# Gated graph layers, then batch-normalised graph convolutions with an exactness fallback

A Trainium2 kernel in Tile, and a series of changes to it. Each change is traced through the code, then its result is given.

`exact_path` runs two `Stream` objects, one over even and one over odd batches, through L = 4 gated layers; `half_step` interleaves the split and aggregation of one stream with the gates of the other. Adjacency rows sit in 18 `row` slots, Pool casts them into `half` tiles, transposing DMAs on SP fill `adjT`, and a store to `adjT_d` keeps the result for the convolution phase. Features are split into F32R high and low parts, TensorE accumulates both in PSUM, and ScalarE and VectorE evaluate the gates and norms. `look` records the largest low half-word of each adjacency row in one column of `low`; `worst` reduces all 128 columns into `flag_i`, and `general_path` runs only when that flag is above zero. Semaphores are generated from the recorded reads and writes of each tile, and each tag's slots are reused as earlier tiles are released.

## The inputs

The reference program's inputs, by name, type and shape:

~~~text
x: float32 [16, 1024, 128]
adj: float32 [16, 1024, 1024]
nodemask: float32 [16, 1024]
L0_gnn_weight: float32 [4, 128, 128]
L0_gnn_w_ih: float32 [4, 384, 128]
L0_gnn_w_hh: float32 [4, 384, 128]
L0_gnn_b_ih: float32 [4, 384]
L0_gnn_b_hh: float32 [4, 384]
L1_gnn_W: float32 [4, 128, 128]
L1_gnn_b: float32 [4, 128]
L1_gnn_gamma: float32 [4, 128]
L1_gnn_beta: float32 [4, 128]
~~~

## The kernel

This version passes the check below.

~~~python
from contextlib import ExitStack
import concourse.bass as bass
import concourse.tile as tile
from concourse import mybir
from concourse.masks import make_identity
from concourse._compat import with_exitstack
F32 = mybir.dt.float32
F32R = mybir.dt.float32r
BF16 = mybir.dt.bfloat16
U16 = mybir.dt.uint16
I32 = mybir.dt.int32
AF = mybir.ActivationFunctionType
ALU = mybir.AluOpType
AX = mybir.AxisListType
P = 128
HALF = 512
EPS = 1e-5
@with_exitstack
def general_path(
    ctx: ExitStack,
    tc: tile.TileContext,
    x: bass.AP,
    adj: bass.AP,
    nodemask: bass.AP,
    g_weight: bass.AP,
    g_w_ih: bass.AP,
    g_w_hh: bass.AP,
    g_b_ih: bass.AP,
    g_b_hh: bass.AP,
    c_w: bass.AP,
    c_b: bass.AP,
    c_gamma: bass.AP,
    c_beta: bass.AP,
    out: bass.AP,
):
    nc = tc.nc
    B, N, C = x.shape
    L = g_weight.shape[0]
    NB = N // P
    NH = N // HALF
    BH = HALF // P
    assert C == P
    const = ctx.enter_context(tc.tile_pool(name="const", bufs=1))
    adjp = ctx.enter_context(tc.tile_pool(name="adjp", bufs=10))
    work = ctx.enter_context(tc.tile_pool(name="work", bufs=2))
    small = ctx.enter_context(tc.tile_pool(name="small", bufs=2))
    dram = ctx.enter_context(tc.tile_pool(name="dram", bufs=1, space=bass.MemoryType.DRAM))
    ps_m = ctx.enter_context(tc.tile_pool(name="ps_m", bufs=1, space=bass.MemoryType.PSUM))
    ps_t = ctx.enter_context(tc.tile_pool(name="ps_t", bufs=2, space=bass.MemoryType.PSUM))
    def acc(tag, name):
        return ps_m.tile([P, HALF], F32, tag=tag, name=name)
    def tmp(name):
        return ps_t.tile([P, HALF], F32, tag="tmp", name=name)
    adjT_d = [dram.tile([N, N], F32, tag=f"adjT{b}", name=f"adjT_d{b}") for b in range(B)]
    xmid_d = [dram.tile([N, C], F32, tag=f"xmid{b}", name=f"xmid_d{b}") for b in range(B)]
    def load_x(b):
        xt = work.tile([P, NB, C], F32, tag="x", name=f"x{b}")
        nc.sync.dma_start(xt, x[b].rearrange("(k p) c -> p k c", p=P))
        return xt
    def load_rows(src, name):
        ts = []
        for j in range(NB):
            t = adjp.tile([P, N], F32, tag="adj", name=f"{name}_{j}")
            nc.sync.dma_start(t, src[j * P : (j + 1) * P, :])
            ts.append(t)
        return ts
    ident = const.tile([P, P], F32, tag="ident", name="ident")
    make_identity(nc, ident)
    eps_t = const.tile([P, 1], F32, tag="eps", name="eps_t")
    nc.vector.memset(eps_t, EPS)
    x0 = load_x(0)
    w_g = const.tile([P, L, C], F32, tag="w_g", name="w_g")
    nc.sync.dma_start(w_g, g_weight.rearrange("l c d -> c l d"))
    w_c = const.tile([P, L, C], F32, tag="w_c", name="w_c")
    w_ihT = const.tile([P, L, 3 * C], F32, tag="w_ihT", name="w_ihT")
    w_hhT = const.tile([P, L, 3 * C], F32, tag="w_hhT", name="w_hhT")
    maskT = const.tile([P, B * NB], F32, tag="maskT", name="maskT")
    NV = 2 * 3 * L + 3 * L
    vecs = const.tile([P, NV], F32, tag="vecs", name="vecs")
    brz = const.tile([P, 3 * L], F32, tag="brz", name="brz")
    with tc.tile_pool(name="prep", bufs=2) as prep:
        for src, dst in ((g_w_hh, w_hhT), (g_w_ih, w_ihT)):
            for i in range(L):
                wn = prep.tile([P, 3, C], F32, tag="wn", name="wn")
                nc.scalar.dma_start(wn, src[i].rearrange("(g p) c -> p g c", p=P))
                pt = tmp("pt_w")
                for g in range(3):
                    nc.tensor.transpose(pt[:, g * P : (g + 1) * P], wn[:, g, :], ident)
                nc.vector.tensor_copy(dst[:, i, :], pt[:, : 3 * P])
        vn = prep.tile([NV, C], F32, tag="vn", name="vn")
        r0 = 0
        for src in (g_b_ih, g_b_hh):
            nc.scalar.dma_start(vn[r0 : r0 + 3 * L, :], src.rearrange("l (g c) -> (l g) c", c=C))
            r0 += 3 * L
        for src in (c_b, c_gamma, c_beta):
            nc.scalar.dma_start(vn[r0 : r0 + L, :], src)
            r0 += L
        pt = tmp("pt_v")
        nc.tensor.transpose(pt[:, :NV], vn, ident[:NV, :NV])
        nc.vector.tensor_copy(vecs, pt[:, :NV])
        nc.vector.tensor_add(brz, vecs[:, : 3 * L], vecs[:, 3 * L : 6 * L])
        mn = prep.tile([P, P], F32, tag="mn", name="mn")
        nc.scalar.dma_start(mn, nodemask.rearrange("b (k p) -> (b k) p", p=P))
        pt = tmp("pt_m")
        nc.tensor.transpose(pt[:, :P], mn, ident)
        nc.vector.tensor_copy(maskT, pt[:, : B * NB])
    nc.scalar.dma_start(w_c, c_w.rearrange("l c d -> c l d"))
    def b_in(i):
        return vecs[:, 3 * i + 2 : 3 * i + 3]
    def b_hn(i):
        return vecs[:, 3 * L + 3 * i + 2 : 3 * L + 3 * i + 3]
    def cvec(kind, i):
        o = 6 * L + kind * L + i
        return vecs[:, o : o + 1]
    feat_pool = ctx.enter_context(tc.tile_pool(name="feat", bufs=1))
    feat = [feat_pool.tile([P, N], F32, tag=f"f{b}", name=f"feat{b}") for b in range(B)]
    def norm_transposed(xt, name):
        stats = small.tile([P, NB, 6], F32, tag="ln_st", name=f"st_{name}")
        mv = small.tile([P, NB, 2], F32, tag="ln_mv", name=f"mv_{name}")
        for k in range(NB):
            nc.vector.bn_stats(stats[:, k, :], xt[:, k, :])
            nc.vector.bn_aggr(mv[:, k, :], stats[:, k, :])
        rs = small.tile([P, NB], F32, tag="ln_rs", name=f"rs_{name}")
        nc.scalar.activation(rs, mv[:, :, 1], AF.Sqrt, bias=eps_t)
        nc.vector.reciprocal(rs, rs)
        y = work.tile([P, NB, C], F32, tag="y", name=f"y_{name}", bufs=1)
        hT = work.tile([P, N], F32, tag="h", name=f"h_{name}", bufs=4)
        for hf in range(NH):
            pt = tmp(f"pt_{name}_{hf}")
            for q in range(BH):
                k = hf * BH + q
                nc.vector.tensor_scalar(
                    y[:, k, :], xt[:, k, :], mv[:, k, 0:1], rs[:, k : k + 1], ALU.subtract, ALU.mult
                )
                nc.tensor.transpose(pt[:, q * P : (q + 1) * P], y[:, k, :], ident)
            nc.scalar.activation(hT[:, hf * HALF : (hf + 1) * HALF], pt, AF.Relu)
        return hT
    def features_times(w, hT, hw, g, name):
        pt = tmp(f"hw_{name}_{g}")
        for q in range(BH):
            j = g * BH + q
            nc.tensor.matmul(pt[:, q * P : (q + 1) * P], hT[:, j * P : (j + 1) * P], w, start=True, stop=True)
        nc.vector.tensor_copy(hw[:, g * HALF : (g + 1) * HALF], pt)
    def aggregate(pm, hw, rows, g):
        for q in range(BH):
            j = g * BH + q
            for hf in range(NH):
                nc.tensor.matmul(
                    pm[hf],
                    hw[:, j * P : (j + 1) * P],
                    rows[j][:, hf * HALF : (hf + 1) * HALF],
                    start=(j == 0),
                    stop=(j == NB - 1),
                )
    def transpose_rows(b, rows, m):
        t = work.tile([P, N], F32, tag="adjT", name=f"adjT{b}_{m}", bufs=NB)
        for hf in range(NH):
            pt = tmp(f"pt_adj{b}_{m}_{hf}")
            for q in range(BH):
                nc.tensor.transpose(
                    pt[:, q * P : (q + 1) * P], rows[hf * BH + q][:, m * P : (m + 1) * P], ident
                )
            nc.scalar.copy(t[:, hf * HALF : (hf + 1) * HALF], pt)
        nc.scalar.dma_start(adjT_d[b][m * P : (m + 1) * P, :], t)
        return t
    def gru_layer(b, i, hT, rows, rowsT):
        nm = f"{b}_{i}"
        hw = work.tile([P, N], F32, tag="hw", name=f"ghw{nm}")
        pm = [acc(f"m{hf}", f"pm{nm}_{hf}") for hf in range(NH)]
        for g in range(NH):
            features_times(w_g[:, i, :], hT, hw, g, f"g{nm}")
            if i > 0:
                upto = -(-NB * ((i - 1) * NH + g + 1) // ((L - 1) * NH))
                while len(rowsT) < upto:
                    rowsT.append(transpose_rows(b, rows, len(rowsT)))
            aggregate(pm, hw, rows, g)
        new = work.tile([P, N], F32, tag="h", name=f"h{nm}", bufs=4)
        for hf in range(NH):
            cols = slice(hf * HALF, (hf + 1) * HALF)
            hin = hT[:, cols]
            m = work.tile([P, HALF], F32, tag="m", name=f"m{nm}_{hf}")
            nc.scalar.copy(m, pm[hf])
            pr, pz, phn, pxn = (acc(t, f"{t}{nm}_{hf}") for t in ("g_r", "g_z", "g_hn", "g_xn"))
            def part(po, wT, g, rhs, start, stop):
                nc.tensor.matmul(po, wT[:, i, g * C : (g + 1) * C], rhs, start=start, stop=stop)
            part(pr, w_hhT, 0, hin, True, False)
            part(pz, w_hhT, 1, hin, True, False)
            part(phn, w_hhT, 2, hin, True, True)
            part(pr, w_ihT, 0, m, False, True)
            part(pxn, w_ihT, 2, m, True, True)
            part(pz, w_ihT, 1, m, False, True)
            r = work.tile([P, HALF], F32, tag="r", name=f"r{nm}_{hf}")
            z = work.tile([P, HALF], F32, tag="z", name=f"z{nm}_{hf}")
            nc.scalar.activation(r, pr, AF.Sigmoid, bias=brz[:, 3 * i : 3 * i + 1])
            nc.vector.scalar_tensor_tensor(r, phn, b_hn(i), r, ALU.add, ALU.mult)
            nc.vector.tensor_add(r, pxn, r)
            nc.scalar.activation(z, pz, AF.Sigmoid, bias=brz[:, 3 * i + 1 : 3 * i + 2])
            nc.scalar.activation(r, r, AF.Tanh, bias=b_in(i))
            ho = new[:, cols]
            nc.vector.tensor_sub(ho, hin, r)
            nc.vector.tensor_mul(ho, ho, z)
            nc.vector.tensor_add(ho, ho, r)
        return new
    def conv_layer(b, i, hT, rows, stats, tags):
        hw = work.tile([P, N], F32, tag="hw", name=f"chw{b}_{i}")
        pm = [acc(t, f"pc{b}_{i}_{t}") for t in tags]
        for g in range(NH):
            features_times(w_c[:, i, :], hT, hw, g, f"c{b}_{i}")
        for g in range(NH):
            aggregate(pm, hw, rows, g)
        for hf in range(NH):
            dst = feat[b][:, hf * HALF : (hf + 1) * HALF]
            nc.scalar.activation(dst, pm[hf], AF.Relu, bias=cvec(0, i))
            nc.vector.bn_stats(stats[:, b * NH + hf, :], dst)
    def tail_norm(b, xt, hT):
        for hf in range(NH):
            pt = tmp(f"pt_x{b}_{hf}")
            for q in range(BH):
                k = hf * BH + q
                nc.tensor.transpose(pt[:, q * P : (q + 1) * P], hT[:, k * P : (k + 1) * P], ident)
            for q in range(BH):
                k = hf * BH + q
                nc.vector.scalar_tensor_tensor(
                    xt[:, k, :],
                    pt[:, q * P : (q + 1) * P],
                    maskT[:, b * NB + k : b * NB + k + 1],
                    xt[:, k, :],
                    ALU.mult,
                    ALU.add,
                )
        nc.gpsimd.dma_start(xmid_d[b].rearrange("(k p) c -> p k c", p=P), xt)
        return norm_transposed(xt, f"mid{b}")
    stats = small.tile([P, B * NH, 6], F32, tag="bn_st", name="stats0")
    xt = x0
    hT = norm_transposed(xt, "in0")
    behind = None
    for b in range(B):
        rows = load_rows(adj[b], f"adj{b}")
        rowsT = []
        hT = gru_layer(b, 0, hT, rows, rowsT)
        if behind is not None:
            conv_layer(b - 1, 0, *behind, stats, ("m0", "m1"))
        hT = gru_layer(b, 1, hT, rows, rowsT)
        if b + 1 < B:
            xt_next = load_x(b + 1)
            hT_next = norm_transposed(xt_next, f"in{b + 1}")
        for i in range(2, L):
            hT = gru_layer(b, i, hT, rows, rowsT)
        cT = tail_norm(b, xt, hT)
        behind = (cT, rowsT)
        if b + 1 < B:
            xt, hT = xt_next, hT_next
    conv_layer(B - 1, 0, *behind, stats, ("m0", "m1"))
    def affine(i, stats):
        mv = small.tile([P, 2], F32, tag="bn_mv", name=f"bn_mv{i}")
        nc.vector.bn_aggr(mv, stats.rearrange("p k s -> p (k s)"))
        sc = small.tile([P, 1], F32, tag="bn_sc", name=f"bn_sc{i}")
        sh = small.tile([P, 1], F32, tag="bn_sh", name=f"bn_sh{i}")
        nc.scalar.activation(sc, mv[:, 1:2], AF.Sqrt, bias=eps_t)
        nc.vector.reciprocal(sc, sc)
        nc.vector.tensor_mul(sc, sc, cvec(1, i))
        nc.vector.tensor_mul(sh, mv[:, 0:1], sc)
        nc.vector.tensor_sub(sh, cvec(2, i), sh)
        return sc, sh
    def normalized(b, i, sc, sh):
        hT = work.tile([P, N], F32, tag="h", name=f"bn{b}_{i}", bufs=4)
        nc.scalar.activation(hT, feat[b], AF.Identity, bias=sh, scale=sc)
        return hT
    sc, sh = affine(0, stats)
    for i in range(1, L):
        stats = small.tile([P, B * NH, 6], F32, tag="bn_st", name=f"stats{i}")
        for b in range(B):
            rows = load_rows(adjT_d[b], f"adjTl{b}_{i}")
            hT = normalized(b, i, sc, sh)
            conv_layer(b, i, hT, rows, stats, ("m0", "m1") if b % 2 == 0 else ("g_r", "g_z"))
        sc, sh = affine(i, stats)
    for b in range(B):
        xt = work.tile([P, NB, C], F32, tag="x", name=f"xo{b}")
        nc.sync.dma_start(xt, xmid_d[b].rearrange("(k p) c -> p k c", p=P))
        hT = normalized(b, L, sc, sh)
        for hf in range(NH):
            pt = tmp(f"pt_o{b}_{hf}")
            for q in range(BH):
                k = hf * BH + q
                nc.tensor.transpose(pt[:, q * P : (q + 1) * P], hT[:, k * P : (k + 1) * P], ident)
            xh = xt[:, hf * BH : (hf + 1) * BH, :].rearrange("p k c -> p (k c)")
            nc.vector.tensor_add(xh, pt, xh)
        nc.gpsimd.dma_start(out[b].rearrange("(k p) c -> p k c", p=P), xt)
@with_exitstack
def exact_path(
    ctx: ExitStack,
    tc: tile.TileContext,
    flag_i,
    x: bass.AP,
    adj: bass.AP,
    nodemask: bass.AP,
    g_weight: bass.AP,
    g_w_ih: bass.AP,
    g_w_hh: bass.AP,
    g_b_ih: bass.AP,
    g_b_hh: bass.AP,
    c_w: bass.AP,
    c_b: bass.AP,
    c_gamma: bass.AP,
    c_beta: bass.AP,
    out: bass.AP,
):
    nc = tc.nc
    B, N, C = x.shape
    L = g_weight.shape[0]
    NB = N // P
    NH = N // HALF
    BH = HALF // P
    assert C == P
    const = ctx.enter_context(tc.tile_pool(name="const", bufs=1))
    small = ctx.enter_context(tc.tile_pool(name="small", bufs=2))
    dram = ctx.enter_context(tc.tile_pool(name="dram", bufs=1, space=bass.MemoryType.DRAM))
    ps_m = ctx.enter_context(tc.tile_pool(name="ps_m", bufs=1, space=bass.MemoryType.PSUM))
    ps_t = ctx.enter_context(tc.tile_pool(name="ps_t", bufs=2, space=bass.MemoryType.PSUM))
    def acc(tag, name):
        return ps_m.tile([P, HALF], F32, tag=tag, name=name)
    def tmp(name):
        return ps_t.tile([P, HALF], F32, tag="tmp", name=name)
    adjT_d = [dram.tile([P, NB, N], BF16, tag=f"adjT{b}", name=f"adjT_d{b}") for b in range(B)]
    xmid_d = [dram.tile([N, C], F32, tag=f"xmid{b}", name=f"xmid_d{b}") for b in range(B)]
    hmid_d = [dram.tile([P, N], F32, tag=f"hmid{b}", name=f"hmid_d{b}") for b in range(B)]
    ident = const.tile([P, P], F32, tag="ident", name="ident")
    make_identity(nc, ident)
    eps_t = const.tile([P, 1], F32, tag="eps", name="eps_t")
    nc.vector.memset(eps_t, EPS)
    ones = const.tile([P, 1], F32, tag="ones", name="ones")
    nc.vector.memset(ones, 1.0)
    low = const.tile([P, B * NB], F32, tag="low", name="low")
    w_c = const.tile([P, L, C], F32, tag="w_c", name="w_c")
    w_mT = const.tile([P, L, 3 * C], F32, tag="w_mT", name="w_mT")
    w_hhT = const.tile([P, L, 3 * C], F32, tag="w_hhT", name="w_hhT")
    maskT = const.tile([P, B * NB], F32, tag="maskT", name="maskT")
    NV = 2 * 3 * L + 3 * L
    vecs = const.tile([P, NV], F32, tag="vecs", name="vecs")
    brz = const.tile([P, 3 * L], F32, tag="brz", name="brz")
    def b_in(i):
        return vecs[:, 3 * i + 2 : 3 * i + 3]
    def b_hn(i):
        return vecs[:, 3 * L + 3 * i + 2 : 3 * L + 3 * i + 3]
    def cvec(kind, i):
        o = 6 * L + kind * L + i
        return vecs[:, o : o + 1]
    def load_weights(prep):
        w_g = prep.tile([P, L, C], F32, tag="w_g", name="w_g", bufs=1)
        nc.sync.dma_start(w_g, g_weight.rearrange("l c d -> c l d"))
        for src in (g_w_hh, g_w_ih):
            for i in range(L):
                wn = prep.tile([P, 3, C], F32, tag="wn", name="wn")
                nc.scalar.dma_start(wn, src[i].rearrange("(g p) c -> p g c", p=P))
                pt = tmp("pt_w")
                for g in range(3):
                    nc.tensor.transpose(pt[:, g * P : (g + 1) * P], wn[:, g, :], ident)
                if src is g_w_hh:
                    nc.vector.tensor_copy(w_hhT[:, i, :], pt[:, : 3 * P])
                    continue
                w_ihT = prep.tile([P, 3 * C], F32, tag="w_ihT", name="w_ihT", bufs=1)
                nc.vector.tensor_copy(w_ihT, pt[:, : 3 * P])
                pg = tmp("pt_g")
                nc.tensor.transpose(pg[:, :P], w_g[:, i, :], ident)
                w_gT = prep.tile([P, P], F32, tag="w_gT", name="w_gT", bufs=1)
                nc.vector.tensor_copy(w_gT, pg[:, :P])
                pw = tmp("pt_wm")
                nc.tensor.matmul(pw[:, : 3 * P], w_gT, w_ihT, start=True, stop=True)
                nc.vector.tensor_copy(w_mT[:, i, :], pw[:, : 3 * P])
        vn = prep.tile([NV, C], F32, tag="vn", name="vn", bufs=1)
        r0 = 0
        for src in (g_b_ih, g_b_hh):
            nc.scalar.dma_start(vn[r0 : r0 + 3 * L, :], src.rearrange("l (g c) -> (l g) c", c=C))
            r0 += 3 * L
        for src in (c_b, c_gamma, c_beta):
            nc.scalar.dma_start(vn[r0 : r0 + L, :], src)
            r0 += L
        pt = tmp("pt_v")
        nc.tensor.transpose(pt[:, :NV], vn, ident[:NV, :NV])
        nc.vector.tensor_copy(vecs, pt[:, :NV])
        nc.vector.tensor_add(brz, vecs[:, : 3 * L], vecs[:, 3 * L : 6 * L])
        mn = prep.tile([P, P], F32, tag="mn", name="mn", bufs=1)
        nc.scalar.dma_start(mn, nodemask.rearrange("b (k p) -> (b k) p", p=P))
        pt = tmp("pt_m")
        nc.tensor.transpose(pt[:, :P], mn, ident)
        nc.vector.tensor_copy(maskT, pt[:, : B * NB])
        nc.scalar.dma_start(w_c, c_w.rearrange("l c d -> c l d"))
    def features_times(work, w, hT, hw, g, name):
        pt = tmp(f"hw_{name}_{g}")
        for q in range(BH):
            j = g * BH + q
            src = hT[:, j * P : (j + 1) * P]
            if w is None:
                nc.tensor.transpose(pt[:, q * P : (q + 1) * P], src, ident)
            else:
                nc.tensor.matmul(pt[:, q * P : (q + 1) * P], src, w, start=True, stop=True)
        cols = slice(g * HALF, (g + 1) * HALF)
        nc.scalar.copy(hw[0][:, cols], pt)
        nc.vector.tensor_sub(hw[1][:, cols], pt, hw[0][:, cols].bitcast(F32))
    def aggregate(pm, hw, rows, g):
        for q in range(BH):
            j = g * BH + q
            for s in range(2):
                for hf in range(NH):
                    nc.tensor.matmul(
                        pm[hf],
                        hw[s][:, j * P : (j + 1) * P],
                        rows[j][:, hf * HALF : (hf + 1) * HALF],
                        start=(j == 0 and s == 0),
                        stop=(j == NB - 1 and s == 1),
                    )
    with ExitStack() as st:
        rowp = st.enter_context(tc.tile_pool(name="rowp", bufs=18))
        work = st.enter_context(tc.tile_pool(name="work", bufs=2))
        rawd = st.enter_context(tc.tile_pool(name="rawd", bufs=2, space=bass.MemoryType.DRAM))
        def load_x(b):
            xt = work.tile([P, NB, C], F32, tag="x", name=f"x{b}", bufs=4)
            nc.scalar.dma_start(xt, x[b].rearrange("(k p) c -> p k c", p=P))
            return xt
        cast, raws = {}, {}
        def load_rows_first(b):
            ts = []
            for j in range(NB):
                f = work.tile([P, N], F32, tag="h", name=f"first{b}_{j}", bufs=7)
                nc.sync.dma_start(f, adj[b][j * P : (j + 1) * P, :])
                t = rowp.tile([P, N], F32R, tag="row", name=f"row{b}_{j}")
                if j % 2 == 0:
                    nc.scalar.copy(t, f)
                else:
                    nc.gpsimd.tensor_copy(t, f)
                look(b, f, j)
                ts.append(t)
            transpose_rows(b, ts)
            return ts
        def copy_rows(b):
            raws[b] = rawd.tile([N, N], F32, tag="raw", name=f"raw{b}")
            with tc.issue_after(cast[b - 2].ins):
                for j in range(NB):
                    nc.gpsimd.dma_start(raws[b][j * P : (j + 1) * P, :], adj[b][j * P : (j + 1) * P, :])
        def load_rows(b):
            ts = []
            for j in range(NB):
                t = rowp.tile([P, N], F32R, tag="row", name=f"row{b}_{j}")
                nc.sync.dma_start(t.bitcast(F32), raws[b][j * P : (j + 1) * P, :])
                ts.append(t)
            transpose_rows(b, ts)
            return ts
        def look(b, row, j):
            lows = row.bitcast(U16).rearrange("p (n t) -> p n t", t=2)[:, :, 0]
            k = b * NB + j
            nc.vector.tensor_reduce(low[:, k : k + 1], lows, axis=AX.X, op=ALU.max)
        def transpose_rows(b, rows):
            adjT = work.tile([P, NB, N], BF16, tag="adjT", name=f"adjT{b}", bufs=1)
            for j in range(NB):
                t = work.tile([P, N], BF16, tag="half", name=f"half{b}_{j}", bufs=4)
                cast[b] = nc.gpsimd.tensor_copy(t, rows[j].bitcast(F32))
                nc.sync.dma_start_transpose(adjT[:, :, j * P : (j + 1) * P], t)
            nc.gpsimd.dma_start(adjT_d[b], adjT)
        def norm(xt, y, name):
            stats = small.tile([P, NB, 6], F32, tag="ln_st", name=f"st_{name}")
            mv = small.tile([P, NB, 2], F32, tag="ln_mv", name=f"mv_{name}")
            for k in range(NB):
                nc.vector.bn_stats(stats[:, k, :], xt[:, k, :])
                nc.vector.bn_aggr(mv[:, k, :], stats[:, k, :])
            rs = small.tile([P, NB], F32, tag="ln_rs", name=f"rs_{name}")
            nc.scalar.activation(rs, mv[:, :, 1], AF.Sqrt, bias=eps_t)
            nc.vector.reciprocal(rs, rs)
            ms = small.tile([P, NB], F32, tag="ln_ms", name=f"ms_{name}")
            nc.vector.scalar_tensor_tensor(ms, mv[:, :, 0], -1.0, rs, ALU.mult, ALU.mult)
            for k in range(NB):
                nc.scalar.activation(
                    y[:, k * P : (k + 1) * P], xt[:, k, :], AF.Relu, bias=ms[:, k : k + 1], scale=rs[:, k : k + 1]
                )
        def turn(y, name):
            hT = work.tile([P, N], F32, tag="h", name=f"h_{name}", bufs=7)
            for hf in range(NH):
                pt = tmp(f"pt_{name}_{hf}")
                for q in range(BH):
                    k = hf * BH + q
                    nc.tensor.transpose(pt[:, q * P : (q + 1) * P], y[:, k * P : (k + 1) * P], ident)
                nc.scalar.copy(hT[:, hf * HALF : (hf + 1) * HALF], pt)
            return hT
        def tail_norm(b, xt, hT):
            for hf in range(NH):
                pt = tmp(f"pt_x{b}_{hf}")
                for q in range(BH):
                    k = hf * BH + q
                    nc.tensor.transpose(pt[:, q * P : (q + 1) * P], hT[:, k * P : (k + 1) * P], ident)
                for q in range(BH):
                    k = hf * BH + q
                    nc.vector.scalar_tensor_tensor(
                        xt[:, k, :],
                        pt[:, q * P : (q + 1) * P],
                        maskT[:, b * NB + k : b * NB + k + 1],
                        xt[:, k, :],
                        ALU.mult,
                        ALU.add,
                    )
            y = work.tile([P, N], F32, tag="h", name=f"y_mid{b}", bufs=7)
            norm(xt, y, f"mid{b}")
            nc.scalar.dma_start(xmid_d[b].rearrange("(k p) c -> p k c", p=P), xt)
            return b, y
        def tail_turn(b, y):
            nc.scalar.dma_start(hmid_d[b], turn(y, f"mid{b}"))
        class Stream:
            def __init__(self, first):
                self.b, self.i, self.tag = first, 0, "AB"[first % 2]
                self.done = None
                self.prepare(first, first_x[first])
                self.prepare_turn()
                self.take(load_rows_first)
                self.looks = NB
            def prepare(self, b, xt):
                y = work.tile([P, N], F32, tag=f"y{self.tag}", name=f"y_in{b}", bufs=1)
                norm(xt, y, f"in{b}")
                self.ready = b, xt, y
            def prepare_turn(self):
                b, xt, y = self.ready
                self.ready = xt, y, turn(y, f"in{b}")
            def take(self, load=load_rows):
                self.xt, self.y, self.hT = self.ready
                self.rows = load(self.b)
                self.looks = 0
                if self.b + 2 < B:
                    copy_rows(self.b + 2)
            def split_step(self):
                nm = f"{self.b}_{self.i}"
                self.hw = [
                    work.tile([P, N], F32R, tag=f"hw{self.tag}{s}", name=f"ghw{s}_{nm}", bufs=1) for s in range(2)
                ]
                for g in range(NH):
                    if self.i > 0:
                        features_times(work, None, self.hT, self.hw, g, f"g{nm}")
                        continue
                    hi, lo, y = (t[:, g * HALF : (g + 1) * HALF] for t in (*self.hw, self.y))
                    nc.scalar.copy(hi, y)
                    nc.vector.tensor_sub(lo, y, hi.bitcast(F32))
            def agg_step(self, g):
                if g == 0:
                    self.pm = [acc(f"m{hf}", f"pm{self.b}_{self.i}_{hf}") for hf in range(NH)]
                aggregate(self.pm, self.hw, self.rows, g)
                if g == NH - 1:
                    self.m = []
                    for hf in range(NH):
                        m = work.tile([P, HALF], F32, tag="m", name=f"m{self.b}_{self.i}_{hf}", bufs=4)
                        nc.scalar.copy(m, self.pm[hf])
                        self.m.append(m)
            def gate_step(self, hf):
                i, nm = self.i, f"{self.b}_{self.i}_{hf}"
                if hf == 0:
                    self.new = work.tile([P, N], F32, tag="h", name=f"h{nm}", bufs=7)
                cols = slice(hf * HALF, (hf + 1) * HALF)
                hin, m = self.hT[:, cols], self.m[hf]
                pr, pz, phn, pxn = (acc(t, f"{t}{nm}") for t in ("g_r", "g_z", "g_hn", "g_xn"))
                def part(po, wT, g, rhs, start, stop):
                    nc.tensor.matmul(po, wT[:, i, g * C : (g + 1) * C], rhs, start=start, stop=stop)
                part(pr, w_hhT, 0, hin, True, False)
                part(pr, w_mT, 0, m, False, True)
                part(phn, w_hhT, 2, hin, True, True)
                part(pxn, w_mT, 2, m, True, True)
                part(pz, w_hhT, 1, hin, True, False)
                part(pz, w_mT, 1, m, False, True)
                r = work.tile([P, HALF], F32, tag="r", name=f"r{nm}")
                z = work.tile([P, HALF], F32, tag="z", name=f"z{nm}")
                nc.scalar.activation(r, pr, AF.Sigmoid, bias=brz[:, 3 * i : 3 * i + 1])
                nc.vector.scalar_tensor_tensor(r, phn, b_hn(i), r, ALU.add, ALU.mult)
                nc.vector.tensor_add(r, pxn, r)
                nc.scalar.activation(r, r, AF.Tanh, bias=b_in(i))
                nc.scalar.activation(z, pz, AF.Sigmoid, bias=brz[:, 3 * i + 1 : 3 * i + 2])
                ho = self.new[:, cols]
                nc.vector.tensor_sub(ho, hin, r)
                nc.vector.tensor_mul(ho, ho, z)
                last = nc.vector.tensor_add(ho, ho, r)
                if i == 0:
                    self.seen = last
                if hf == NH - 1:
                    self.hT = self.new
                    self.i += 1
            def behind(self):
                if self.done:
                    tail_turn(*self.done)
                    self.done = None
            def ahead(self):
                if self.b + 2 >= B:
                    return
                if self.i == 1:
                    self.next_x = load_x(self.b + 2)
                if self.i == 2:
                    self.prepare(self.b + 2, self.next_x)
                if self.i == 3:
                    self.prepare_turn()
            def finish(self):
                if self.i == L:
                    self.done = tail_norm(self.b, self.xt, self.hT)
                    self.b, self.i = self.b + 2, 0
                    if self.b < B:
                        self.take()
            def look_on(self):
                if self.i == 0 or self.looks == NB:
                    return
                with tc.issue_after(self.seen.ins):
                    for _ in range(3):
                        if self.looks < NB:
                            look(self.b, self.rows[self.looks], self.looks)
                            self.looks += 1
        first_x = [load_x(b) for b in range(2)]
        with tc.tile_pool(name="prep", bufs=3) as prep:
            load_weights(prep)
        sa, sb = Stream(0), Stream(1)
        def half_step(one, two, first=False):
            if one.i > 0:
                one.split_step()
            if not first:
                two.gate_step(0)
                two.gate_step(1)
            if one.i == 0:
                one.split_step()
            one.agg_step(0)
            one.behind()
            if not first:
                two.ahead()
            one.look_on()
            one.agg_step(1)
            if not first:
                two.finish()
        for s in range(B // 2 * L):
            half_step(sa, sb, s == 0)
            half_step(sb, sa)
        sb.gate_step(0)
        sa.behind()
        sb.gate_step(1)
        sb.finish()
        sb.behind()
    worst = small.tile([P, 1], F32, tag="worst", name="worst")
    nc.vector.tensor_reduce(worst, low, axis=AX.X, op=ALU.max)
    pt = tmp("pt_flag")
    nc.tensor.matmul(pt[:1, :1], worst, ones, start=True, stop=True)
    nc.vector.tensor_copy(flag_i, pt[:1, :1])
    feat_pool = ctx.enter_context(tc.tile_pool(name="feat", bufs=1))
    adjp = ctx.enter_context(tc.tile_pool(name="adjp", bufs=12))
    work = ctx.enter_context(tc.tile_pool(name="work2", bufs=2))
    feat = [feat_pool.tile([P, N], F32, tag=f"f{b}", name=f"feat{b}") for b in range(B)]
    def load_adjT(b, i):
        ts = []
        for j in range(NB):
            t = adjp.tile([P, N], BF16, tag="packed", name=f"packed{b}_{i}_{j}")
            nc.sync.dma_start(t, adjT_d[b][:, j, :])
            r = adjp.tile([P, N], F32R, tag="wide", name=f"wide{b}_{i}_{j}")
            if j % 3 == 1:
                nc.scalar.copy(r, t)
            else:
                nc.vector.tensor_copy(r, t)
            ts.append(r)
        return ts
    def affine(i, stats):
        mv = small.tile([P, 2], F32, tag="bn_mv", name=f"bn_mv{i}")
        nc.vector.bn_aggr(mv, stats.rearrange("p k s -> p (k s)"))
        sc = small.tile([P, 1], F32, tag="bn_sc", name=f"bn_sc{i}")
        sh = small.tile([P, 1], F32, tag="bn_sh", name=f"bn_sh{i}")
        nc.scalar.activation(sc, mv[:, 1:2], AF.Sqrt, bias=eps_t)
        nc.vector.reciprocal(sc, sc)
        nc.vector.tensor_mul(sc, sc, cvec(1, i))
        nc.vector.tensor_mul(sh, mv[:, 0:1], sc)
        nc.vector.tensor_sub(sh, cvec(2, i), sh)
        return sc, sh
    def conv_input(b, i, aff):
        hT = work.tile([P, N], F32, tag="h", name=f"bn{b}_{i}")
        if i == 0:
            nc.sync.dma_start(hT, hmid_d[b])
        else:
            nc.scalar.activation(hT, feat[b], AF.Identity, bias=aff[1], scale=aff[0])
        return hT
    def conv_hw(b, i, hT):
        hw = [work.tile([P, N], F32R, tag=f"hw{s}", name=f"chw{s}_{b}_{i}") for s in range(2)]
        for g in range(NH):
            features_times(work, w_c[:, i, :], hT, hw, g, f"c{b}_{i}")
        return hw
    def conv_out(b, i, hw, rows, stats):
        pm = [acc(t, f"pc{b}_{i}_{t}") for t in (("m0", "m1") if b % 2 == 0 else ("g_r", "g_z"))]
        for g in range(NH):
            aggregate(pm, hw, rows, g)
        for hf in range(NH):
            dst = feat[b][:, hf * HALF : (hf + 1) * HALF]
            nc.scalar.activation(dst, pm[hf], AF.Relu, bias=cvec(0, i))
            nc.vector.bn_stats(stats[:, b * NH + hf, :], dst)
    aff = None
    for i in range(L):
        stats = small.tile([P, B * NH, 6], F32, tag="bn_st", name=f"stats{i}")
        hw = conv_hw(0, i, conv_input(0, i, aff))
        for b in range(B):
            rows = load_adjT(b, i)
            hw_next = conv_hw(b + 1, i, conv_input(b + 1, i, aff)) if b + 1 < B else None
            conv_out(b, i, hw, rows, stats)
            hw = hw_next
        aff = affine(i, stats)
    for b in range(B):
        xt = work.tile([P, NB, C], F32, tag="x", name=f"xo{b}", bufs=4)
        nc.sync.dma_start(xt, xmid_d[b].rearrange("(k p) c -> p k c", p=P))
        hT = conv_input(b, L, aff)
        for hf in range(NH):
            pt = tmp(f"pt_o{b}_{hf}")
            for q in range(BH):
                k = hf * BH + q
                nc.tensor.transpose(pt[:, q * P : (q + 1) * P], hT[:, k * P : (k + 1) * P], ident)
            xh = xt[:, hf * BH : (hf + 1) * BH, :].rearrange("p k c -> p (k c)")
            nc.vector.tensor_add(xh, pt, xh)
        nc.gpsimd.dma_start(out[b].rearrange("(k p) c -> p k c", p=P), xt)
@with_exitstack
def kernel_body(ctx: ExitStack, tc: tile.TileContext, *args):
    nc = tc.nc
    flagp = ctx.enter_context(tc.tile_pool(name="flagp", bufs=1))
    flag_i = flagp.tile([1, 1], I32, tag="flag", name="flag_i")
    exact_path(tc, flag_i, *args)
    inexact = nc.values_load(flag_i, min_val=0, max_val=1 << 24)
    with tc.If(inexact > 0):
        general_path(tc, *args)
_INS = [
    "x",
    "adj",
    "nodemask",
    "L0_gnn_weight",
    "L0_gnn_w_ih",
    "L0_gnn_w_hh",
    "L0_gnn_b_ih",
    "L0_gnn_b_hh",
    "L1_gnn_W",
    "L1_gnn_b",
    "L1_gnn_gamma",
    "L1_gnn_beta",
]
_OUTS = [((16, 1024, 128), "float32")]
def kernel(**inputs):
    import numpy as _np
    import concourse.bacc as _bacc
    import concourse.tile as _tile
    from concourse import mybir as _mybir
    from concourse.bass_utils import run_bass_kernel_spmd as _run
    nc = _bacc.Bacc("TRN2", target_bir_lowering=False, num_devices=1)
    arrays, args = {}, []
    for name in _INS:
        a = _np.ascontiguousarray(inputs[name])
        arrays[f"in_{name}_dram"] = a
        args.append(nc.dram_tensor(f"in_{name}_dram", a.shape, _mybir.dt.from_np(a.dtype), kind="ExternalInput").ap())
    for i, (shape, dtype) in enumerate(_OUTS):
        dt = _mybir.dt.from_np(_np.dtype(dtype))
        args.append(nc.dram_tensor(f"out_{i}_dram", shape, dt, kind="ExternalOutput").ap())
    with _tile.TileContext(nc) as tc:
        kernel_body(tc, *args)
    r = _run(nc, [arrays], core_ids=[0])
    got = tuple(r.results[0][f"out_{i}_dram"] for i in range(len(_OUTS)))
    return got[0]
~~~

## The check

Each version is built for the chip and then run in the instruction-level simulator with its race detector on. The run must end, and the outputs must be finite and agree with the reference within bounds. A version can fail by a data race (a PSUM bank conflict among them), a semaphore race, a deadlock, NaN or inf, wrong values, a read of memory that it has not written, or a refusal by the build. The simulator fills memory that was never written with NaN and refuses most reads of bytes that still belong to an earlier tile. Tile gives a tile its slot at its first write; tiles of one tag take their slots in the order in which the code first writes them, while other ready work may be reordered; a deadlock over slots is found when the kernel is built.

## Change 1, to the kernel above

~~~diff
--- before.py
+++ after.py
@@ -413,11 +413,11 @@
         rowp = st.enter_context(tc.tile_pool(name="rowp", bufs=18))
         work = st.enter_context(tc.tile_pool(name="work", bufs=2))
         rawd = st.enter_context(tc.tile_pool(name="rawd", bufs=2, space=bass.MemoryType.DRAM))
-        def load_x(b):
+        def load_x(b, eng):
             xt = work.tile([P, NB, C], F32, tag="x", name=f"x{b}", bufs=4)
-            nc.scalar.dma_start(xt, x[b].rearrange("(k p) c -> p k c", p=P))
+            eng.dma_start(xt, x[b].rearrange("(k p) c -> p k c", p=P))
             return xt
-        cast, raws = {}, {}
+        raws = {}
         def load_rows_first(b):
             ts = []
             for j in range(NB):
@@ -430,32 +430,26 @@
                     nc.gpsimd.tensor_copy(t, f)
                 look(b, f, j)
                 ts.append(t)
-            transpose_rows(b, ts)
             return ts
         def copy_rows(b):
             raws[b] = rawd.tile([N, N], F32, tag="raw", name=f"raw{b}")
-            with tc.issue_after(cast[b - 2].ins):
-                for j in range(NB):
-                    nc.gpsimd.dma_start(raws[b][j * P : (j + 1) * P, :], adj[b][j * P : (j + 1) * P, :])
+            for j in range(NB):
+                nc.gpsimd.dma_start(raws[b][j * P : (j + 1) * P, :], adj[b][j * P : (j + 1) * P, :])
         def load_rows(b):
             ts = []
             for j in range(NB):
                 t = rowp.tile([P, N], F32R, tag="row", name=f"row{b}_{j}")
                 nc.sync.dma_start(t.bitcast(F32), raws[b][j * P : (j + 1) * P, :])
                 ts.append(t)
-            transpose_rows(b, ts)
             return ts
         def look(b, row, j):
             lows = row.bitcast(U16).rearrange("p (n t) -> p n t", t=2)[:, :, 0]
             k = b * NB + j
             nc.vector.tensor_reduce(low[:, k : k + 1], lows, axis=AX.X, op=ALU.max)
-        def transpose_rows(b, rows):
-            adjT = work.tile([P, NB, N], BF16, tag="adjT", name=f"adjT{b}", bufs=1)
-            for j in range(NB):
-                t = work.tile([P, N], BF16, tag="half", name=f"half{b}_{j}", bufs=4)
-                cast[b] = nc.gpsimd.tensor_copy(t, rows[j].bitcast(F32))
-                nc.sync.dma_start_transpose(adjT[:, :, j * P : (j + 1) * P], t)
-            nc.gpsimd.dma_start(adjT_d[b], adjT)
+        def transpose_rows(b, row, j, adjT):
+            t = work.tile([P, N], BF16, tag="half", name=f"half{b}_{j}", bufs=4)
+            nc.gpsimd.tensor_copy(t, row.bitcast(F32))
+            nc.sync.dma_start_transpose(adjT[:, :, j * P : (j + 1) * P], t)
         def norm(xt, y, name):
             stats = small.tile([P, NB, 6], F32, tag="ln_st", name=f"st_{name}")
             mv = small.tile([P, NB, 2], F32, tag="ln_mv", name=f"mv_{name}")
@@ -496,12 +490,12 @@
                         ALU.mult,
                         ALU.add,
                     )
+            nc.gpsimd.dma_start(xmid_d[b].rearrange("(k p) c -> p k c", p=P), xt)
             y = work.tile([P, N], F32, tag="h", name=f"y_mid{b}", bufs=7)
             norm(xt, y, f"mid{b}")
-            nc.scalar.dma_start(xmid_d[b].rearrange("(k p) c -> p k c", p=P), xt)
             return b, y
         def tail_turn(b, y):
-            nc.scalar.dma_start(hmid_d[b], turn(y, f"mid{b}"))
+            nc.gpsimd.dma_start(hmid_d[b], turn(y, f"mid{b}"))
         class Stream:
             def __init__(self, first):
                 self.b, self.i, self.tag = first, 0, "AB"[first % 2]
@@ -510,7 +504,8 @@
                 self.prepare_turn()
                 self.take(load_rows_first)
                 self.looks = NB
-            def prepare(self, b, xt):
+            def prepare(self, b, xt=None):
+                xt = xt or load_x(b)
                 y = work.tile([P, N], F32, tag=f"y{self.tag}", name=f"y_in{b}", bufs=1)
                 norm(xt, y, f"in{b}")
                 self.ready = b, xt, y
@@ -521,8 +516,6 @@
                 self.xt, self.y, self.hT = self.ready
                 self.rows = load(self.b)
                 self.looks = 0
-                if self.b + 2 < B:
-                    copy_rows(self.b + 2)
             def split_step(self):
                 nm = f"{self.b}_{self.i}"
                 self.hw = [
@@ -584,7 +577,7 @@
                 if self.b + 2 >= B:
                     return
                 if self.i == 1:
-                    self.next_x = load_x(self.b + 2)
+                    self.next_x = load_x(self.b + 2, nc.gpsimd)
                 if self.i == 2:
                     self.prepare(self.b + 2, self.next_x)
                 if self.i == 3:
@@ -596,14 +589,20 @@
                     if self.b < B:
                         self.take()
             def look_on(self):
-                if self.i == 0 or self.looks == NB:
+                if self.i == 0:
                     return
+                if self.i == 1:
+                    if self.b + 2 < B:
+                        copy_rows(self.b + 2)
+                    adjT = work.tile([P, NB, N], BF16, tag="adjT", name=f"adjT{self.b}", bufs=1)
+                    for j in range(NB):
+                        transpose_rows(self.b, self.rows[j], j, adjT)
+                    nc.gpsimd.dma_start(adjT_d[self.b], adjT)
                 with tc.issue_after(self.seen.ins):
-                    for _ in range(3):
-                        if self.looks < NB:
-                            look(self.b, self.rows[self.looks], self.looks)
-                            self.looks += 1
-        first_x = [load_x(b) for b in range(2)]
+                    while self.looks < min(3 * self.i, NB):
+                        look(self.b, self.rows[self.looks], self.looks)
+                        self.looks += 1
+        first_x = [load_x(b, nc.sync) for b in range(2)]
         with tc.tile_pool(name="prep", bufs=3) as prep:
             load_weights(prep)
         sa, sb = Stream(0), Stream(1)
@@ -623,14 +622,15 @@
             one.agg_step(1)
             if not first:
                 two.finish()
-        for s in range(B // 2 * L):
-            half_step(sa, sb, s == 0)
-            half_step(sb, sa)
-        sb.gate_step(0)
-        sa.behind()
-        sb.gate_step(1)
-        sb.finish()
-        sb.behind()
+        with tc.manual_schedule(engines={mybir.EngineType.Pool, mybir.EngineType.SP}):
+            for s in range(B // 2 * L):
+                half_step(sa, sb, s == 0)
+                half_step(sb, sa)
+            sb.gate_step(0)
+            sa.behind()
+            sb.gate_step(1)
+            sb.finish()
+            sb.behind()
     worst = small.tile([P, 1], F32, tag="worst", name="worst")
     nc.vector.tensor_reduce(worst, low, axis=AX.X, op=ALU.max)
     pt = tmp("pt_flag")
~~~

The change moves the adjacency casts, transposes and `copy_rows` from `take` into `look_on` at layer 1, moves several DMAs to other queues, and wraps the main loop in `tc.manual_schedule` for Pool and SP. Two things are to be checked: whether the printed Pool and SP orders let every `half`, `adjT` and `row` slot come free, and whether `raws` is filled before `load_rows` reads it.

On Pool, one `look_on` at `self.i == 1` prints eight `copy_rows` DMAs (none for batches 14 and 15), eight casts into `half`, then the `adjT_d` store; on SP it prints eight transposes. Cast j, for j ≥ 4, needs the slot read by transpose j−4, which needs cast j−4 and the `adjT` slot. The previous `adjT` had all its transposes and its store printed in an earlier `look_on`. `load_rows` finds 16 of 18 `row` slots in use, so its third load waits for the stream's old rows, whose casts, looks and last `agg_step` are already printed. Every wait points backwards, so both fixed orders advance.

`copy_rows(self.b + 2)` fills `raws[b]` at layer 1, and `load_rows` reads that same DRAM tile in `take`, once `i` has reached L. The SP loads therefore wait for the Pool DMAs' completion semaphores, the order that the Trainium skill's page "DMA: Bandwidth & Descriptors" requires. The eight loads of `raws[2]` are printed before `raws[4]` is filled.

Verdict: it passes the check.

Result: the version passed the check.

## Change 2, to the kernel above

~~~diff
--- before.py
+++ after.py
@@ -415,7 +415,7 @@
         rawd = st.enter_context(tc.tile_pool(name="rawd", bufs=2, space=bass.MemoryType.DRAM))
         def load_x(b):
             xt = work.tile([P, NB, C], F32, tag="x", name=f"x{b}", bufs=4)
-            nc.scalar.dma_start(xt, x[b].rearrange("(k p) c -> p k c", p=P))
+            nc.sync.dma_start(xt, x[b].rearrange("(k p) c -> p k c", p=P))
             return xt
         cast, raws = {}, {}
         def load_rows_first(b):
@@ -496,12 +496,12 @@
                         ALU.mult,
                         ALU.add,
                     )
+            nc.gpsimd.dma_start(xmid_d[b].rearrange("(k p) c -> p k c", p=P), xt)
             y = work.tile([P, N], F32, tag="h", name=f"y_mid{b}", bufs=7)
             norm(xt, y, f"mid{b}")
-            nc.scalar.dma_start(xmid_d[b].rearrange("(k p) c -> p k c", p=P), xt)
             return b, y
         def tail_turn(b, y):
-            nc.scalar.dma_start(hmid_d[b], turn(y, f"mid{b}"))
+            nc.gpsimd.dma_start(hmid_d[b], turn(y, f"mid{b}"))
         class Stream:
             def __init__(self, first):
                 self.b, self.i, self.tag = first, 0, "AB"[first % 2]
@@ -510,7 +510,8 @@
                 self.prepare_turn()
                 self.take(load_rows_first)
                 self.looks = NB
-            def prepare(self, b, xt):
+            def prepare(self, b, xt=None):
+                xt = xt or load_x(b)
                 y = work.tile([P, N], F32, tag=f"y{self.tag}", name=f"y_in{b}", bufs=1)
                 norm(xt, y, f"in{b}")
                 self.ready = b, xt, y
@@ -570,66 +571,51 @@
                 ho = self.new[:, cols]
                 nc.vector.tensor_sub(ho, hin, r)
                 nc.vector.tensor_mul(ho, ho, z)
-                last = nc.vector.tensor_add(ho, ho, r)
-                if i == 0:
-                    self.seen = last
+                nc.vector.tensor_add(ho, ho, r)
                 if hf == NH - 1:
                     self.hT = self.new
                     self.i += 1
-            def behind(self):
-                if self.done:
-                    tail_turn(*self.done)
-                    self.done = None
-            def ahead(self):
-                if self.b + 2 >= B:
-                    return
-                if self.i == 1:
-                    self.next_x = load_x(self.b + 2)
-                if self.i == 2:
-                    self.prepare(self.b + 2, self.next_x)
-                if self.i == 3:
+            def between(self):
+                if self.i == 2 and self.b + 2 < B:
+                    self.prepare(self.b + 2)
+                if self.i == 3 and self.b + 2 < B:
                     self.prepare_turn()
-            def finish(self):
                 if self.i == L:
                     self.done = tail_norm(self.b, self.xt, self.hT)
                     self.b, self.i = self.b + 2, 0
                     if self.b < B:
                         self.take()
-            def look_on(self):
-                if self.i == 0 or self.looks == NB:
-                    return
-                with tc.issue_after(self.seen.ins):
-                    for _ in range(3):
-                        if self.looks < NB:
-                            look(self.b, self.rows[self.looks], self.looks)
-                            self.looks += 1
+            def behind(self):
+                if self.done:
+                    tail_turn(*self.done)
+                    self.done = None
+            def filler_look(self):
+                if self.b < B and self.looks < NB:
+                    look(self.b, self.rows[self.looks], self.looks)
+                    self.looks += 1
         first_x = [load_x(b) for b in range(2)]
         with tc.tile_pool(name="prep", bufs=3) as prep:
             load_weights(prep)
         sa, sb = Stream(0), Stream(1)
         def half_step(one, two, first=False):
-            if one.i > 0:
-                one.split_step()
+            one.split_step()
             if not first:
                 two.gate_step(0)
                 two.gate_step(1)
-            if one.i == 0:
-                one.split_step()
+            one.behind()
+            one.filler_look()
             one.agg_step(0)
-            one.behind()
+            one.filler_look()
             if not first:
-                two.ahead()
-            one.look_on()
+                two.between()
             one.agg_step(1)
-            if not first:
-                two.finish()
         for s in range(B // 2 * L):
             half_step(sa, sb, s == 0)
             half_step(sb, sa)
         sb.gate_step(0)
         sa.behind()
         sb.gate_step(1)
-        sb.finish()
+        sb.between()
         sb.behind()
     worst = small.tile([P, 1], F32, tag="worst", name="worst")
     nc.vector.tensor_reduce(worst, low, axis=AX.X, op=ALU.max)
~~~

The change merges `ahead` and `finish` into `between`, replaces `look_on` with two `filler_look` calls per half step, and moves DMAs to the sync and gpsimd queues. Two things are to be checked: whether every column of `low` is written before `take` resets `looks`, and whether the `x`, `h` and `row` slots come free in the new order of first writes.

`load_rows_first` writes eight columns of `low` for each of batches 0 and 1. Every later batch gets `self.looks = 0` in `take`, called from `between` while its stream is `two`. That stream is then `one` in four half steps, i = 0 to 3, before its last gates bring `i` to L. Two `filler_look` calls in each make 4 × 2 = 8 = NB, so columns 16 to 127 are written too, those of batch 15 by s = 31.

`x0` to `x3` fill the four `x` slots. `x4` is loaded when batch 2 reaches i = 2, after `tail_norm(0)` has printed both `norm` and the `xmid_d` store. For `h`, the fullest moments in print hold five tiles, such as the old and new state of one stream, the state of the other, and both prepared inputs, against seven slots. A `take` loads eight rows with two `row` slots spare; the old rows' casts, fillers and final `agg_step(1)` all stand in earlier half steps, so the other six come free.

Verdict: it passes the check.

Result: the version passed the check.

## Change 3, on top of change 1

~~~diff
--- before.py
+++ after.py
@@ -490,9 +490,9 @@
                         ALU.mult,
                         ALU.add,
                     )
-            nc.gpsimd.dma_start(xmid_d[b].rearrange("(k p) c -> p k c", p=P), xt)
             y = work.tile([P, N], F32, tag="h", name=f"y_mid{b}", bufs=7)
             norm(xt, y, f"mid{b}")
+            nc.gpsimd.dma_start(xmid_d[b].rearrange("(k p) c -> p k c", p=P), xt)
             return b, y
         def tail_turn(b, y):
             nc.gpsimd.dma_start(hmid_d[b], turn(y, f"mid{b}"))
@@ -503,9 +503,8 @@
                 self.prepare(first, first_x[first])
                 self.prepare_turn()
                 self.take(load_rows_first)
-                self.looks = NB
-            def prepare(self, b, xt=None):
-                xt = xt or load_x(b)
+                self.looked = True
+            def prepare(self, b, xt):
                 y = work.tile([P, N], F32, tag=f"y{self.tag}", name=f"y_in{b}", bufs=1)
                 norm(xt, y, f"in{b}")
                 self.ready = b, xt, y
@@ -515,7 +514,7 @@
             def take(self, load=load_rows):
                 self.xt, self.y, self.hT = self.ready
                 self.rows = load(self.b)
-                self.looks = 0
+                self.turned, self.looked = 0, False
             def split_step(self):
                 nm = f"{self.b}_{self.i}"
                 self.hw = [
@@ -591,17 +590,20 @@
             def look_on(self):
                 if self.i == 0:
                     return
-                if self.i == 1:
+                if self.turned == 0:
+                    self.adjT = work.tile([P, NB, N], BF16, tag="adjT", name=f"adjT{self.b}", bufs=1)
                     if self.b + 2 < B:
                         copy_rows(self.b + 2)
-                    adjT = work.tile([P, NB, N], BF16, tag="adjT", name=f"adjT{self.b}", bufs=1)
-                    for j in range(NB):
-                        transpose_rows(self.b, self.rows[j], j, adjT)
-                    nc.gpsimd.dma_start(adjT_d[self.b], adjT)
-                with tc.issue_after(self.seen.ins):
-                    while self.looks < min(3 * self.i, NB):
-                        look(self.b, self.rows[self.looks], self.looks)
-                        self.looks += 1
+                if self.turned == NB:
+                    return
+                for j in range(self.turned, min(self.turned + 3, NB)):
+                    if not self.looked:
+                        with tc.issue_after(self.seen.ins):
+                            look(self.b, self.rows[j], j)
+                    transpose_rows(self.b, self.rows[j], j, self.adjT)
+                self.turned = min(self.turned + 3, NB)
+                if self.turned == NB:
+                    nc.gpsimd.dma_start(adjT_d[self.b], self.adjT)
         first_x = [load_x(b, nc.sync) for b in range(2)]
         with tc.tile_pool(name="prep", bufs=3) as prep:
             load_weights(prep)
~~~

The change spreads each batch's looks and transposes over successive `look_on` calls, three rows at a time into `self.adjT`, and issues the `xmid_d` store after `norm`. Two things are to be checked: whether the single `adjT` slot can serve both streams under the fixed Pool and SP orders, and whether every column of `low` is written before `worst` is reduced.

The tag `adjT` has `bufs=1`. Its slot is taken by the first transpose into the tile and released after `nc.gpsimd.dma_start(adjT_d[self.b], self.adjT)`, printed when `turned` reaches 8. `sa` turns batch 0's rows 0–2 at i = 1, 3–5 at i = 2 and 6–7 at i = 3. `sb`'s call at i = 1 lies between the first two, so SP's printed order is batch 0 rows 0–2, batch 1 rows 0–2, batch 0 rows 3–5.

Batch 1's first transpose waits for the slot of batch 0's `adjT`. That slot waits for the store, the store for batch 0's transposes 3–7, and these stand behind batch 1's transpose on SP, whose order is fixed. The circle is closed. Pool stops as well: batch 1's three `half` tiles and batch 0's row 3 hold all four slots, so the cast of row 4 waits. Batch 2's `load_rows`, further back on SP, starve its gates.

For `low`, the calls print 3 + 3 + 2 = 8 columns per later batch, which is complete; the build stops before any run.

Verdict: it deadlocks.

Result: the version deadlocked.

~~~text
DeadlockException: Deadlock detected!
Tile adjT1_785 (needed by I-797, InstDmaTransposeAnt from kernel.py::452) is waiting for a slot of tag 'adjT' of pool 'work' (bufs=1); all of that tag's slots are held by adjT0_639.
Tile half0_4_934 (needed by I-935, InstTensorCopy from kernel.py::451) is waiting for a slot of tag 'half' of pool 'work' (bufs=4); all of that tag's slots are held by half0_3_931, half1_0_795, half1_1_798, half1_2_801.
Tile g_r2_0_1_1548 (needed by I-1552, InstMatmult from kernel.py::548) is waiting for a slot of tag 'g_r' of pool 'ps_m' (bufs=1); all of that tag's slots are held by g_r2_0_0_1528.
Tile g_hn2_0_1_1550 (needed by I-1554, InstMatmult from kernel.py::548) is waiting for a slot of tag 'g_hn' of pool 'ps_m' (bufs=1); all of that tag's slots are held by g_hn2_0_0_1530.
[cut]
~~~

## Change 4, on top of change 1

~~~diff
--- before.py
+++ after.py
@@ -490,9 +490,9 @@
                         ALU.mult,
                         ALU.add,
                     )
-            nc.gpsimd.dma_start(xmid_d[b].rearrange("(k p) c -> p k c", p=P), xt)
             y = work.tile([P, N], F32, tag="h", name=f"y_mid{b}", bufs=7)
             norm(xt, y, f"mid{b}")
+            nc.gpsimd.dma_start(xmid_d[b].rearrange("(k p) c -> p k c", p=P), xt)
             return b, y
         def tail_turn(b, y):
             nc.gpsimd.dma_start(hmid_d[b], turn(y, f"mid{b}"))
@@ -504,8 +504,7 @@
                 self.prepare_turn()
                 self.take(load_rows_first)
                 self.looks = NB
-            def prepare(self, b, xt=None):
-                xt = xt or load_x(b)
+            def prepare(self, b, xt):
                 y = work.tile([P, N], F32, tag=f"y{self.tag}", name=f"y_in{b}", bufs=1)
                 norm(xt, y, f"in{b}")
                 self.ready = b, xt, y
@@ -515,7 +514,7 @@
             def take(self, load=load_rows):
                 self.xt, self.y, self.hT = self.ready
                 self.rows = load(self.b)
-                self.looks = 0
+                self.turned, self.looked = 0, False
             def split_step(self):
                 nm = f"{self.b}_{self.i}"
                 self.hw = [
~~~

The change issues the `xmid_d` store after `norm`, makes `xt` a required argument of `prepare`, and has `take` set `turned` and `looked` in place of `looks`. Two things are to be checked: whether the `xmid_d` store's place in the Pool order lets the `x` slots come free, and whether `look_on` writes the columns of `low` for every batch.

`x0` and `x1` are loaded before the loop, and `x2` and `x3` take the other two `x` slots. The slot of `x0` is next wanted by `x4`, whose Pool load is printed in `ahead` when batch 2 reaches i = 1. The `xmid_d` store of batch 0 is printed earlier on Pool, in `tail_norm`, and waits for the VectorE updates of `xt`; `norm`, the other reader, is printed before it. The `x` slots come free.

`__init__` calls `take` and then sets `self.looks = NB`, which is 8. After the diff, `looks` is assigned by that line and by `self.looks += 1`, while `take` sets `turned` and `looked`. When a stream moves to batch 2 or 3, `while self.looks < min(3 * self.i, NB)` compares 8 with 3, 6 and 8, and is false each time.

Only `load_rows_first` then calls `look`, giving 2 × 8 = 16 columns. `low` has 128, and `nc.vector.tensor_reduce(worst, low, axis=AX.X, op=ALU.max)` reads them all, so 112 columns are read unwritten. On a chip the flag would depend on whatever bytes those columns hold.

Verdict: it reads memory that it has not written, or goes out of bounds.

Result: the version read memory that it had not written, or went out of bounds.

~~~text
RuntimeError: Attempt to read data for sbuf tensor low_130 (id: 10) accessed memory that's partially uninitialized
~~~

## Change 5, on top of change 1

~~~diff
--- before.py
+++ after.py
@@ -490,9 +490,9 @@
                         ALU.mult,
                         ALU.add,
                     )
-            nc.gpsimd.dma_start(xmid_d[b].rearrange("(k p) c -> p k c", p=P), xt)
             y = work.tile([P, N], F32, tag="h", name=f"y_mid{b}", bufs=7)
             norm(xt, y, f"mid{b}")
+            nc.gpsimd.dma_start(xmid_d[b].rearrange("(k p) c -> p k c", p=P), xt)
             return b, y
         def tail_turn(b, y):
             nc.gpsimd.dma_start(hmid_d[b], turn(y, f"mid{b}"))
@@ -504,8 +504,7 @@
                 self.prepare_turn()
                 self.take(load_rows_first)
                 self.looks = NB
-            def prepare(self, b, xt=None):
-                xt = xt or load_x(b)
+            def prepare(self, b, xt):
                 y = work.tile([P, N], F32, tag=f"y{self.tag}", name=f"y_in{b}", bufs=1)
                 norm(xt, y, f"in{b}")
                 self.ready = b, xt, y
@@ -605,7 +604,6 @@
         first_x = [load_x(b, nc.sync) for b in range(2)]
         with tc.tile_pool(name="prep", bufs=3) as prep:
             load_weights(prep)
-        sa, sb = Stream(0), Stream(1)
         def half_step(one, two, first=False):
             if one.i > 0:
                 one.split_step()
@@ -623,6 +621,7 @@
             if not first:
                 two.finish()
         with tc.manual_schedule(engines={mybir.EngineType.Pool, mybir.EngineType.SP}):
+            sa, sb = Stream(0), Stream(1)
             for s in range(B // 2 * L):
                 half_step(sa, sb, s == 0)
                 half_step(sb, sa)
~~~

The change constructs both `Stream` objects inside `tc.manual_schedule`, issues the `xmid_d` store after `norm`, and makes `xt` a required argument of `prepare`. Two things are to be checked: whether the loads and copies of `load_rows_first` can proceed in printed order on SP and Pool with seven `h` slots, and whether the `xmid_d` store precedes on Pool any load that needs its `x` slot.

`prepare_turn` writes its `h_in` tile before `load_rows_first` starts, and that tile stays until the layer-0 gates. The eight `first` tiles therefore rotate through six `h` slots in `Stream(0)` and five in `Stream(1)`. A reused slot waits for an earlier `first` tile's `look` on VectorE and its copy, on ScalarE for even rows and on Pool for odd ones. Pool prints the copies of rows 1, 3, 5 and 7 in order; each waits for its own load, printed before it on SP, and for one of 16 rows in 18 `row` slots. SP waits for copies and looks printed earlier, and Pool for loads printed earlier, so neither order can block the other.

Four `x` slots hold `x0` to `x3`. `x4` needs the slot of `x0`, and its Pool load is printed when batch 2 reaches i = 1. The store of `x0` is printed on Pool inside `finish`, before batch 2's first layer, and waits for VectorE's updates of `xt`. `x5` stands to the store of `x1` in the same order, one half step on.

Verdict: it passes the check.

Result: the version passed the check.

## Change 6, on top of change 5

~~~diff
--- before.py
+++ after.py
@@ -492,10 +492,10 @@
                     )
             y = work.tile([P, N], F32, tag="h", name=f"y_mid{b}", bufs=7)
             norm(xt, y, f"mid{b}")
-            nc.gpsimd.dma_start(xmid_d[b].rearrange("(k p) c -> p k c", p=P), xt)
+            nc.scalar.dma_start(xmid_d[b].rearrange("(k p) c -> p k c", p=P), xt)
             return b, y
         def tail_turn(b, y):
-            nc.gpsimd.dma_start(hmid_d[b], turn(y, f"mid{b}"))
+            nc.scalar.dma_start(hmid_d[b], turn(y, f"mid{b}"))
         class Stream:
             def __init__(self, first):
                 self.b, self.i, self.tag = first, 0, "AB"[first % 2]
@@ -604,6 +604,7 @@
         first_x = [load_x(b, nc.sync) for b in range(2)]
         with tc.tile_pool(name="prep", bufs=3) as prep:
             load_weights(prep)
+        sa, sb = Stream(0), Stream(1)
         def half_step(one, two, first=False):
             if one.i > 0:
                 one.split_step()
@@ -621,7 +622,6 @@
             if not first:
                 two.finish()
         with tc.manual_schedule(engines={mybir.EngineType.Pool, mybir.EngineType.SP}):
-            sa, sb = Stream(0), Stream(1)
             for s in range(B // 2 * L):
                 half_step(sa, sb, s == 0)
                 half_step(sb, sa)
~~~

The change issues the `xmid_d` and `hmid_d` stores from the scalar queue and constructs both `Stream` objects before `tc.manual_schedule` begins. Two things are to be checked: whether the `x` and `h` slots those stores read come free without a cycle through the fixed Pool and SP orders, and whether the set-up work of `load_rows_first` is complete for the loop's first readers of `row`.

The `xmid_d` store of batch 0 is now a ScalarE DMA, printed in `tail_norm` after `norm`. It needs the VectorE updates of `xt`, which come from batch 0's layer-3 gates. The Pool load of `x4`, which reuses that slot, is printed when batch 2 reaches i = 1, so Pool waits on ScalarE for work printed earlier, and that work needs nothing behind the load. The `hmid_d` store reads the `h` tile of `turn` and is printed directly after it. At most five `h` tiles have a reader still to come in print, such as both states of a gate step, the other stream's state and two prepared inputs; seven slots exist.

`load_rows_first` writes each `row` tile by one copy, on ScalarE or Pool. The loop's first readers are `aggregate` on TensorE and the casts on Pool at i = 1, and both are recorded as dependent on that copy. Set-up waits on no loop work: the two `h_in` tiles hold two `h` slots, at least five rotate, and 16 rows fit 18 slots. The readers therefore find complete rows.

Verdict: it passes the check.

Result: the version passed the check.

## Change 7, on top of change 5

~~~diff
--- before.py
+++ after.py
@@ -514,7 +514,7 @@
             def take(self, load=load_rows):
                 self.xt, self.y, self.hT = self.ready
                 self.rows = load(self.b)
-                self.looks = 0
+                self.turned, self.looked = 0, False
             def split_step(self):
                 nm = f"{self.b}_{self.i}"
                 self.hw = [
@@ -590,20 +590,24 @@
             def look_on(self):
                 if self.i == 0:
                     return
-                if self.i == 1:
+                if self.turned == 0:
+                    self.adjT = work.tile([P, NB, N], BF16, tag="adjT", name=f"adjT{self.b}", bufs=1)
                     if self.b + 2 < B:
                         copy_rows(self.b + 2)
-                    adjT = work.tile([P, NB, N], BF16, tag="adjT", name=f"adjT{self.b}", bufs=1)
-                    for j in range(NB):
-                        transpose_rows(self.b, self.rows[j], j, adjT)
-                    nc.gpsimd.dma_start(adjT_d[self.b], adjT)
-                with tc.issue_after(self.seen.ins):
-                    while self.looks < min(3 * self.i, NB):
-                        look(self.b, self.rows[self.looks], self.looks)
-                        self.looks += 1
+                if self.turned == NB:
+                    return
+                for j in range(self.turned, min(self.turned + 3, NB)):
+                    if not self.looked:
+                        with tc.issue_after(self.seen.ins):
+                            look(self.b, self.rows[j], j)
+                    transpose_rows(self.b, self.rows[j], j, self.adjT)
+                self.turned = min(self.turned + 3, NB)
+                if self.turned == NB:
+                    nc.gpsimd.dma_start(adjT_d[self.b], self.adjT)
         first_x = [load_x(b, nc.sync) for b in range(2)]
         with tc.tile_pool(name="prep", bufs=3) as prep:
             load_weights(prep)
+        sa, sb = Stream(0), Stream(1)
         def half_step(one, two, first=False):
             if one.i > 0:
                 one.split_step()
@@ -621,7 +625,6 @@
             if not first:
                 two.finish()
         with tc.manual_schedule(engines={mybir.EngineType.Pool, mybir.EngineType.SP}):
-            sa, sb = Stream(0), Stream(1)
             for s in range(B // 2 * L):
                 half_step(sa, sb, s == 0)
                 half_step(sb, sa)
~~~

The change spreads the looks and transposes over `look_on` calls, three rows at a time into `self.adjT`, and constructs both `Stream` objects before `tc.manual_schedule`. Two things are to be checked: whether `looked` and `turned` lead to every column of `low` being written, and whether each stream's `adjT` can obtain the tag's one slot under the fixed Pool and SP orders.

`take` sets `looked` to False for every batch, so each `look_on` call prints a `look` beside each transpose: rows 0–2 at i = 1, 3–5 at i = 2, 6–7 at i = 3. That covers all eight columns of each batch. For batches 0 and 1 it also rewrites columns taken from `f`, now from F32R copies, whose lost low bits `tensor_sub(lo, y, hi.bitcast(F32))` presumes. That could hide an inexact row, which touches only values, and the build comes first.

The `adjT` tag has one slot, released after the store printed when `turned` reaches 8, in `sa`'s call at i = 3 for batch 0. `sb`'s call at i = 1 stands between `sa`'s first and second, so SP prints batch 0 rows 0–2, batch 1 rows 0–2, then batch 0 rows 3–5.

Batch 1's first transpose needs the slot; the slot needs batch 0's store; the store needs batch 0's transposes 3–7; those are behind batch 1's transpose in SP's fixed order. On Pool, three `half` tiles of batch 1 and one of batch 0 fill all four slots, so row 4's cast waits too. Neither fixed order can move.

Verdict: it deadlocks.

Result: the version deadlocked.

~~~text
DeadlockException: Deadlock detected!
Tile adjT1_788 (needed by I-801, InstDmaTransposeAnt from kernel.py::452) is waiting for a slot of tag 'adjT' of pool 'work' (bufs=1); all of that tag's slots are held by adjT0_639.
Tile half0_4_942 (needed by I-943, InstTensorCopy from kernel.py::451) is waiting for a slot of tag 'half' of pool 'work' (bufs=4); all of that tag's slots are held by half0_3_938, half1_0_799, half1_1_803, half1_2_807.
Tile g_r2_0_1_1564 (needed by I-1568, InstMatmult from kernel.py::548) is waiting for a slot of tag 'g_r' of pool 'ps_m' (bufs=1); all of that tag's slots are held by g_r2_0_0_1544.
Tile g_hn2_0_1_1566 (needed by I-1570, InstMatmult from kernel.py::548) is waiting for a slot of tag 'g_hn' of pool 'ps_m' (bufs=1); all of that tag's slots are held by g_hn2_0_0_1546.
[cut]
~~~
